# A change to a kernel

A Trainium2 kernel in raw Bass. Each change is traced through the code before it is run; then its result is given, and at the end why.

## The inputs

The reference program's inputs, by name, type and shape:

~~~text
L0_attn_x: float32 [2, 1024, 256]
L0_attn_wq: float32 [256, 256]
L0_attn_wk: float32 [256, 256]
L0_attn_wv: float32 [256, 256]
L0_attn_wo: float32 [256, 256]
L0_attn_fq1_w: float32 [16, 16]
L0_attn_fq1_b: float32 [16]
L0_attn_fq2_w: float32 [16, 16]
L0_attn_fq2_b: float32 [16]
L0_attn_fk1_w: float32 [16, 16]
L0_attn_fk1_b: float32 [16]
L0_attn_fk2_w: float32 [16, 16]
L0_attn_fk2_b: float32 [16]
L0_attn_norm_w: float32 [16]
L0_ffn_ln1_w: float32 [256]
L0_ffn_wq: float32 [256, 2048]
L0_ffn_wk: float32 [256, 512]
L0_ffn_wv: float32 [256, 512]
L0_ffn_wo: float32 [2048, 256]
L0_ffn_ln2_w: float32 [256]
L0_ffn_gate_w: float32 [256, 8]
L0_ffn_w1: float32 [8, 256, 1024]
L0_ffn_w2: float32 [8, 1024, 256]
L0_ffn_w3: float32 [8, 256, 1024]
~~~

## The kernel

This version passes the check below. Parts that the changes do not touch are left out, as marked.

~~~python
from contextlib import ExitStack
import concourse.bass as bass
from concourse import mybir
F32 = mybir.dt.float32
F32R = mybir.dt.float32r
BF16 = mybir.dt.bfloat16
U32 = mybir.dt.uint32
ALU = mybir.AluOpType
ACT = mybir.ActivationFunctionType
AX = mybir.AxisListType
P = 128
D = 256
KB = D // P
BATCH, SEQ = 2, 1024
NT = BATCH * SEQ // P
TB = SEQ // P
DK = 16
HB = P // DK
NH, NKV, DH = 32, 8, 64
G = NH // NKV
E, F = 8, 1024
FB = F // P
TOPK = 2
NS = TOPK * NT + E - 1
UR = 3
assert NS % UR == 0
RUN = NS // UR
HALF = SEQ // 2
# ... lines 29 to 35 stand in the diff
STEP_ITEM = ["H0", "H1", "H2", "V2", "F0", "F1", "F2", "V1"]
def item_of(t):
    n, ct = divmod(t, TB)
    kind, i = STEP_ITEM[ct]
# ... lines 40 to 58 left out
def build(nc, a, out):
    ctx = ExitStack()
    with ctx:
        def sb(name, shape, dt=F32):
            return ctx.enter_context(nc.sbuf_tensor(name, shape, dt))
        def wait_alone(engine, sem, value):
            value = engine.to_reg(value)
            engine.wait_ge(S("constants_ready"), NCONST)
            engine.wait_ge(sem, value)
        def turned_bank(t, k):
            return wide[:, 2 * t + k, :] if t < 2 else bank[2 * (t - 2) + k][:]
        def score_bank(t, h):
            if t % TB < TB // 2:
                return wide[:, h, :]
# ... lines 73 to 78 stand in the diff
        def S(name):
            if name not in sems:
                sems[name] = ctx.enter_context(nc.semaphore(name))
            return sems[name]
        bank = [ctx.enter_context(nc.psum_tensor(f"bank{i}", [P, 512], F32)) for i in range(4)]
        wide = ctx.enter_context(nc.psum_tensor("wide", [P, 4, 512], F32))
        x_all = sb("x_all", [P, NT, D])
        acc = sb("acc", [P, NT, D])
        rT_all = sb("rT_all", [P, KB, NT * P])
        wo2 = sb("wo2", [P, NKV, 2, D])
# ... lines 89 to 94 stand in the diff
        def part(at, n, pattern, **dims):
            return arena[:, at:at + n].rearrange(pattern, **dims)
        w_size = KB * F
        w1_e = [part((3 * u) * w_size, w_size, "p (k f) -> p k f", k=KB) for u in range(UR)]
        w3_e = [part((3 * u + 1) * w_size, w_size, "p (k f) -> p k f", k=KB) for u in range(UR)]
        w2_e = [part((3 * u + 2) * w_size, w_size, "p (f d) -> p f d", f=FB) for u in range(UR)]
        wnat = part(0, 4 * KB * D, "p (w k d) -> p w k d", w=4, k=KB)
        small = sb("small", [DK, 4 * DK + 5])
        rep = sb("rep", [DK, HB, DK])
        bd = sb("bd", [P, HB, DK])
        fdiagT = sb("fdiagT", [P, 4, HB, DK])
        wfeat = part(4 * KB * D, 4 * KB * D, "p (w k d) -> p w k d", w=4, k=KB)
        wvT = part(8 * KB * D, KB * D, "p (k d) -> p k d", k=KB)
        woT = part(9 * KB * D, KB * D, "p (k d) -> p k d", k=KB)
        smallr = sb("smallr", [P, 5])
        fbias = smallr[:, 0:4]
        normw = smallr[:, 4:5]
        fbias_q = sb("fbias_q", [P, 1])
        ln1 = sb("ln1", [P, KB])
        ln2 = sb("ln2", [P, KB])
# ... lines 115 to 122 stand in the diff
        def pair_tile(i):
            n = KB * BATCH * P
            return spare[:, i * n:(i + 1) * n].rearrange("p (k b c) -> p k b c", k=KB, b=BATCH)
        at = 14336
        def stage1(i):
            n = KB * BATCH * P
            return arena[:, at + i * n:at + (i + 1) * n]
        xn = stage1(0).rearrange("p (b d) -> p b d", b=BATCH)
        xnT = stage1(1).rearrange("p (k b c) -> p k b c", k=KB, b=BATCH)
        q1s = pair_tile(0)
        k1s = pair_tile(1)
        qT = pair_tile(2)
        kT = pair_tile(3)
        ktok = pair_tile(4)
        kvt = pair_tile(7)
        state = stage1(2).rearrange("p (k b c) -> p k b c", k=KB, b=BATCH)
        osq = pair_tile(5)
# ... lines 140 to 145 stand in the diff
        rstd = sb("rstd", [P, BATCH])
        aon = stage1(5).rearrange("p (b d) -> p b d", b=BATCH)
        rn = stage1(6).rearrange("p (b d) -> p b d", b=BATCH)
        ysum = sb("ysum", [P, BATCH])
        junk = stage1(7).rearrange("p (b d) -> p b d", b=BATCH)
        wq_g = sb("wq_g", [P, 2, KB, G * DH])
        wkv_g = sb("wkv_g", [P, 2, KB, 2 * DH])
        khi = sb("khi", [P, 3 * HALF], F32R)
# ... lines 154 to 157 left out
        probs = [part(i * G * SEQ, G * SEQ, "p (h m) -> p h m", h=G) for i in range(2)]
# ... lines 159 to 161 left out
        pT = [[part(2 * G * SEQ + (i * TB + m) * G * P, G * P, "p (o c) -> p (o c)", o=1) for m in range(TB)] for i in range(2)]
# ... lines 163 to 178 left out
        hrstd = sb("hrstd", [P, NT])
        hmean = sb("hmean", [P, NT, 2])
# ... lines 181 to 215 left out
        zeros = sb("zeros", [P, D])
# ... lines 217 to 222 left out
        xs = nc.dram_tensor("xs", (NS * P, D), F32, kind="Internal").ap()
# ... lines 224 to 278 left out
        def _(gp):
            nc.gpsimd.memset(ident[:], 0.0).then_inc(S("constants_ready"), 1)
            nc.gpsimd.memset(tri[:], 1.0).then_inc(S("constants_ready"), 1)
            nc.gpsimd.memset(headmask[:], 1.0).then_inc(S("constants_ready"), 1)
            nc.gpsimd.memset(eps[:], EPS).then_inc(S("constants_ready"), 1)
            nc.gpsimd.memset(neghalf[:], -0.5).then_inc(S("constants_ready"), 1)
            nc.gpsimd.iota(experts[:], [[1, E]], base=0, channel_multiplier=0,
                           allow_small_or_imprecise_dtypes=True).then_inc(S("constants_ready"), 1)
            nc.gpsimd.iota(hundreds[:], [[P, NT]], base=0, channel_multiplier=0,
                           allow_small_or_imprecise_dtypes=True).then_inc(S("constants_ready"), 1)
            nc.gpsimd.iota(slotno[:], [[1, NS]], base=0, channel_multiplier=0,
                           allow_small_or_imprecise_dtypes=True).then_inc(S("constants_ready"), 1)
            nc.gpsimd.memset(ones[:], 1.0).then_inc(S("constants_ready"), 1)
            nc.gpsimd.memset(zeros[:], 0.0).then_inc(S("constants_ready"), 1)
            nc.gpsimd.memset(restart[:], 1.0).then_inc(S("constants_ready"), 1)
            nc.gpsimd.memset(change[:], 0.0).then_inc(S("constants_ready"), 1)
            nc.gpsimd.memset(starts[:], 0.0).then_inc(S("constants_ready"), 1)
            gp.wait_ge(S("constants_ready"), 13)
            nc.gpsimd.affine_select(out=ident[:], in_=ident[:], compare_op=ALU.not_equal, fill=1.0, base=0,
                                    pattern=[[-1, P]], channel_multiplier=1).then_inc(S("constants_ready"), 1)
            nc.gpsimd.affine_select(out=tri[:], in_=tri[:], compare_op=ALU.is_ge, fill=0.0, base=0,
                                    pattern=[[1, P]], channel_multiplier=-1).then_inc(S("constants_ready"), 1)
            nc.gpsimd.affine_select(out=headmask[:], in_=headmask[:], compare_op=ALU.is_ge, fill=0.0, base=0,
                                    pattern=[[-DK, HB]], channel_multiplier=1).then_inc(S("constants_ready"), 1)
            nc.gpsimd.memset(restart[:, :, 0:1], 0.0).then_inc(S("constants_ready"), 1)
            nc.gpsimd.memset(starts[:, 0:NS:RUN], 1.0).then_inc(S("constants_ready"), 1)
            gp.wait_ge(S("constants_ready"), 18)
            nc.gpsimd.affine_select(out=headmask[:], in_=headmask[:], compare_op=ALU.is_ge, fill=0.0, base=DK - 1,
                                    pattern=[[DK, HB]], channel_multiplier=-1).then_inc(S("constants_ready"), 1)
# ... lines 308 to 315 stand in the diff
            def x_power(part):
                gp.wait_ge(S("ve_x"), part + 1)
# ... lines 318 to 341 stand in the diff
                gp.wait_ge(S("khi_ready"), i + 1)
                if i:
                    gp.wait_ge(S("k_doubled"), i)
                nc.gpsimd.tensor_copy(khi[DH:P, cols], khi[0:DH, cols]).then_inc(S("khi_doubled"), 1)
                gp.wait_ge(S("khi_doubled"), i + 1)
                gp.wait_ge(S("klo_ready"), i + 1)
                nc.gpsimd.tensor_copy(klo[DH:P, cols], klo[0:DH, cols]).then_inc(S("k_doubled"), 1)
            gp.wait_ge(S("rT_ready"), TB)
            nc.gpsimd.memset(causal, 0.0).then_inc(S("causal_cleared"), 1)
            gp.wait_ge(S("causal_cleared"), 1)
            nc.gpsimd.affine_select(out=causal[:, SEQ - P:SEQ], in_=causal[:, SEQ - P:SEQ], compare_op=ALU.is_ge, fill=MASKED, base=0,
                                    pattern=[[-1, P]], channel_multiplier=1).then_inc(S("causal_ready"), 1)
            gp.wait_ge(S("causal_ready"), 1)
            double(0, 0)
            doubled = 1
            for t in range(TILES + 1):
                item = item_of(t - 1) if t else None
                if item and item[1] == 0:
                    if t > 1:
                        gp.wait_ge(S("rinv_spread"), t - 1)
                    double(item[0], item[2])
                    doubled += 1
                if t:
                    gp.wait_ge(S("k_doubled"), doubled)
                    gp.wait_ge(S("rinv_ready"), t)
                    nc.gpsimd.tensor_copy(spread[(t - 1) % 2].rearrange("p x (u d) -> p x u d", u=2),
                                          rinv[:, (t - 1) % 2].rearrange("p (u x o) -> p x u o", x=2, o=1).to_broadcast([P, 2, 2, DH])).then_inc(S("rinv_spread"), 1)
            gp.wait_ge(S("k_doubled"), 2 * NSEQ)
            power(0, NT, hrstd[:], hve[:], "ve_h", "rstd_h")
            gp.wait_ge(S("t_ready"), 1)
            gp.wait_ge(S("rows_known"), 1)
            gp.wait_ge(S("xs_zeroed"), 16)
# ... lines 374 to 378 left out
            with gp.Fori(0, NS // UR) as it:
                for u in range(UR):
                    gp.wait_ge(S(f"y_ready{u}"), it + 1)
                    gp.dma_start(ys_v[:, bass.ds(it + u * RUN, 1)].rearrange("p o d -> p (o d)"), y_sb[u][:]).then_inc(S(f"ys_stored{u}"), 16)
            for u in range(UR):
                gp.wait_ge(S(f"ys_stored{u}"), 16 * (NS // UR))
            for t in range(NT):
                for k in range(TOPK):
                    nc.gpsimd.indirect_dma_start(out=yg[:, t, k], out_offset=None, in_=ys,
                                                 in_offset=bass.IndirectOffsetOnAxis(ap=rowi[:, k, t:t + 1], axis=0)).then_inc(S(f"gathered{t // 4}"), 16)
        @block.scalar
        def _(act):
            act.dma_start(x_all[:], a["L0_attn_x"].rearrange("b (t p) d -> p (b t) d", p=P)).then_inc(S("x_loaded"), 16)
            act.wait_ge(S("small_psum"), 1)
            nc.scalar.copy(smallr[:], bank[3][:, 4 * DK:4 * DK + 5]).then_inc(S("smallr_ready"), 1)
            act.wait_ge(S("smallr_ready"), 1)
            nc.scalar.activation(fbias_q[:], smallr[:, 0:1], ACT.Copy, scale=DK ** -0.5).then_inc(S("fbias_q_ready"), 1)
            act.wait_ge(S("fbias_q_ready"), 1)
            act.wait_ge(S("wT_psum"), 1)
            nc.scalar.copy(wvT, bank[2][:].rearrange("p (k d) -> p k d", k=KB)).then_inc(S("wT_ready"), 1)
            act.wait_ge(S("wT_psum"), 2)
            nc.scalar.activation(woT, bank[3][:].rearrange("p (k d) -> p k d", k=KB), ACT.Copy, scale=normw).then_inc(S("wT_ready"), 1)
            for n in range(4):
                act.wait_ge(S("wfeat_psum"), n + 1)
# ... lines 403 to 475 stand in the diff
                    return
                at = place_in_half(n, half)
                src = bank_of(item)
                act.wait_ge(S("projected"), n * 6 + half * 3 + i + 1)
                if i == 0:
                    nc.scalar.copy(khi[0:DH, at:at + HALF], src[0:DH]).then_inc(S("khi_ready"), 1)
                    nc.scalar.copy(vT[:, half * HALF:(half + 1) * HALF], src[DH:P]).then_inc(S("vT_ready"), 1)
                else:
                    for u in range(2):
                        ins = nc.scalar.activation(qhl[0:DH, 2 * (i - 1) + u, at:at + HALF], src[u * DH:(u + 1) * DH], ACT.Copy, scale=DH ** -0.5)
                    ins.then_inc(S("qhi_ready"), 1)
            def exponent(t, h):
                w = (t % TB + 1) * P
                act.wait_ge(S("nmax_ready"), G * t + h + 1)
                nc.scalar.activation(probs[t % 2][:, h, 0:w], probs[t % 2][:, h, 0:w], ACT.Exp, bias=nmax[:, t % 2, h:h + 1], scale=-1.0,
                                     accum_out=rsum[:, t % 2, h:h + 1]).then_inc(S("exp_done"), 1)
            def evacuate_part(t, p):
                for m in third(t, p):
                    j = blocks_before(t) + m
                    if j % 2 == 0:
                        act.wait_ge(S("pT_psum"), j + 1)
                        nc.scalar.copy(*turned_to(t, m)).then_inc(S("pT_even"), 1)
# ... lines 498 to 537 left out
            with act.Fori(0, NS // UR) as it:
                for u in range(UR):
# ... lines 540 to 547 left out
                    nc.scalar.copy(y_sb[u][:], bank[u][:, 0:D]).then_inc(S(f"y_ready{u}"), 1)
            for quarter in range(4):
                cols = slice(quarter * (NT // 4), (quarter + 1) * (NT // 4))
                act.wait_ge(S("mean_f"), quarter + 1)
                nc.scalar.activation(hve[:, cols], hmean[:, cols, 1], ACT.Sqrt, bias=eps[:, 0:1]).then_inc(S("std_f"), 1)
        @block.vector
        def _(v):
            v.wait_ge(S("constants_ready"), NCONST)
            v.wait_ge(S("small_psum"), 1)
            v.wait_ge(S("smallr_ready"), 1)
            for n in range(4):
                ins = nc.vector.tensor_tensor(fdiagT[:, n], bank[3][:, n * DK:(n + 1) * DK].rearrange("p (o e) -> p o e", o=1).to_broadcast([P, HB, DK]),
                                              headmask[:].rearrange("p (h o) -> p h o", o=1).to_broadcast([P, HB, DK]), ALU.mult)
            ins.then_inc(S("fdiag_ready"), 1)
            v.wait_ge(S("ln_loaded"), 16 * (2 * KB + 1))
            for k in range(KB):
                ins = nc.vector.tensor_scalar(gate[:, k], gate[:, k], ln2[:, k:k + 1], None, ALU.mult)
            ins.then_inc(S("gate_ready"), 1)
            v.wait_ge(S("x_loaded"), 16)
            def x_statistics(part):
                tiles = [i for i in range(NT) if (i % TB > 0) == part]
                for i in tiles:
                    ins = nc.vector.bn_stats(stf[:, i], x_all[:, i])
                ins.then_inc(S("ve_x_st"), 1)
                v.wait_ge(S("ve_x_st"), part + 1)
                for i in tiles:
                    ins = nc.vector.bn_aggr(hmean[:, i], stf[:, i])
# ... lines 575 to 674 stand in the diff
                src = bank_of(item)
                at = 0 if i == "V" else place_in_half(n, half)
                if i == "V":
                    v.wait_ge(S("v2_psum"), 2 * n + half + 1)
                    nc.vector.tensor_copy(vt[:, n % 2, half * TB // 2:(half + 1) * TB // 2], src[:, 0:TB // 2 * DH].rearrange("p (t d) -> p t d", d=DH)).then_inc(S("v2_ready"), 1)
                elif i == 0:
                    v.wait_ge(S("khi_ready"), n * 2 + half + 1)
                    v.wait_ge(S("vT_ready"), n * 2 + half + 1)
                    nc.vector.tensor_tensor(klo[0:DH, at:at + HALF], src[0:DH], khi[0:DH, at:at + HALF].bitcast(F32), ALU.subtract).then_inc(S("klo_ready"), 1)
                else:
                    v.wait_ge(S("qhi_ready"), n * 4 + half * 2 + i)
                    for u in range(2):
                        h = 2 * (i - 1) + u
                        ins = nc.vector.scalar_tensor_tensor(out=qhl[DH:P, h, at:at + HALF], in0=src[u * DH:(u + 1) * DH], scalar=DH ** -0.5,
                                                             in1=qhl[0:DH, h, at:at + HALF].bitcast(F32), op0=ALU.mult, op1=ALU.subtract)
                    ins.then_inc(S("qlo_ready"), 1)
            def maximum(t, h):
                w = (t % TB + 1) * P
                v.wait_ge(S("scores2"), G * t + h + 1)
                nc.vector.tensor_tensor_reduce(out=probs[t % 2][:, h, 0:w], in0=score_bank(t, h)[:, 0:w], in1=causal[:, SEQ - w:SEQ], scale=-1.0, scalar=-MASKED,
                                               op0=ALU.add, op1=ALU.min, accum_out=nmax[:, t % 2, h:h + 1]).then_inc(S("nmax_ready"), 1)
# ... lines 696 to 703 left out
            for t in range(TILES + 2):
# ... lines 705 to 725 left out
                if weighing:
                    n, ct = divmod(t - 2, TB)
                    v.wait_ge(S("proj2"), t - 1)
                    at = acc[:, n % BATCH * TB + ct]
# ... lines 730 to 810 left out
            for quarter in range(4):
# ... lines 812 to 827 left out
                nc.vector.reciprocal(hrstd[:, tiles[0]:tiles[-1] + 1], hve[:, tiles[0]:tiles[-1] + 1]).then_inc(S("rstd_f"), 1)
                v.wait_ge(S("rstd_f"), quarter + 1)
                for i in tiles:
                    nc.vector.tensor_scalar(acc[:, i], acc[:, i], hmean[:, i, 0:1], hrstd[:, i:i + 1], ALU.subtract, ALU.mult).then_inc(S("fn_ready"), 1)
                for i in tiles:
                    v.wait_ge(S("fn_ready"), i + 1)
                    nc.vector.tensor_tensor(x_all[:, i], x_all[:, i], acc[:, i], ALU.add).then_inc(S("out_ready"), 1)
        @block.tensor
        def _(pe):
            mm = nc.tensor.matmul
            pe.wait_ge(S("constants_ready"), NCONST)
            pe.wait_ge(S("small_loaded"), 16 * 9)
            mm(bank[3][:, 0:4 * DK + 5], rep[:].rearrange("p h e -> p (h e)"), small[:], start=True, stop=True).then_inc(S("small_psum"), 1)
# ... lines 841 to 848 left out
            for n in range(4):
                for k in range(KB):
                    for f in range(KB):
                        ins = mm(wide[:, n, (k * KB + f) * P:(k * KB + f + 1) * P], wnat[:, n // 2, f, k * P:(k + 1) * P],
                                 fdiagT[:, n].rearrange("p h e -> p (h e)"), start=True, stop=True)
# ... lines 854 to 860 stand in the diff
                            ins = nc.tensor.transpose(to[:, (k * BATCH + b) * P:(k * BATCH + b + 1) * P], src(k, b), ident[:])
                    ins.then_inc(S(given), 1)
                def feature(to, n, given):
                    for f in range(KB):
                        for k in range(KB):
# ... lines 866 to 878 stand in the diff
                        for m in range(3):
                            for j in range(4):
                                dst = bank[2][j * 32:(j + 1) * 32, (k * BATCH + b) * P:(k * BATCH + b + 1) * P]
# ... lines 882 to 924 stand in the diff
                    for b in range(BATCH):
                        for k in range(KB):
# ... lines 927 to 963 stand in the diff
                if i == "V":
                    pe.wait_ge(S("v2_ready"), 2 * n + half + 1)
                elif i == 0:
# ... lines 967 to 976 left out
            def project(item):
# ... lines 978 to 991 left out
                for k in range(KB):
                    w = wkv_g[:, g % 2, k] if i == 0 else wq_g[:, g % 2, k, (i - 1) * P:i * P]
                    at = b * SEQ + half * HALF
# ... lines 995 to 1005 left out
            def score(t, h):
                n, ct = divmod(t, TB)
                if ct == 0 and h == 0:
                    pe.wait_ge(S("k_doubled"), n * 2 + 1)
                    pe.wait_ge(S("qlo_ready"), n * 4 + 1)
                if ct == 0 and h == 2:
                    pe.wait_ge(S("qlo_ready"), n * 4 + 2)
                if ct == TB // 2 and h == 0:
                    pe.wait_ge(S("k_doubled"), n * 2 + 2)
                    pe.wait_ge(S("qlo_ready"), n * 4 + 4)
                if t:
                    pe.wait_ge(S("nmax_ready"), scores_read(t, h))
                w = (ct + 1) * P
                at = place_in_half(n, ct >= TB // 2) + ct % (TB // 2) * P
                q = qhl[:, h, at:at + P]
                for half in range(1 if w <= HALF else 2):
                    lo, cols = place_in_half(n, half), min(w - half * HALF, HALF)
                    dst = score_bank(t, h)[:, half * HALF:half * HALF + cols]
                    mm(dst, q, khi[:, lo:lo + cols], start=True, stop=False)
                    ins = mm(dst, q, klo[:, lo:lo + cols], start=False, stop=True)
                ins.then_inc(S("scores2"), 1)
# ... lines 1027 to 1146 left out
~~~

## The check

Each version is built for the chip and then run in the instruction-level simulator with its race detector on. The run must end, and the outputs must be finite and agree with the reference within bounds. A version can fail by a data race, a semaphore race, a deadlock, NaN or inf, wrong values, a read of memory that it has not written, or a refusal by the build. The simulator fills memory that was never written with NaN and refuses most reads of bytes that still belong to an earlier tile. The race detector takes semaphore waits and drains, with what follows from them, as order. Queue order serves between TensorE's matmuls and transposes, except in the row-tile case below; on another engine it does not order a compute instruction's write after an earlier compute instruction's read, whatever the distance. It also counts as data races, when nothing orders them, two engines on one PSUM bank and 32-partition quadrant, reads included; two matmuls from different row tiles of one tiling mode into one bank and quadrant; and two Pool instructions in which different Q7 cores both read or both write the same 16 partitions, the cores being counted from each operand's start partition. A wait on an engine's compute instruction covers its earlier compute instructions. Most reads of SBUF or PSUM bytes last written under another tensor's name are refused, padding included.

## Change 1, to the kernel above

~~~diff
--- before.py
+++ after.py
@@ -29,7 +29,9 @@
 PAIRS = TB * (TB + 1) // 2
 EPS = 1e-5
 MASKED = -1e30
-NCONST = 23
+NCONST = 25
+ROWS = 4
+HR = HB // ROWS
 ROUTED = 13
 NSEQ = NKV * BATCH
 TILES = NSEQ * TB
@@ -73,6 +75,8 @@
             return wide[:, 2 * (h % 2):2 * (h % 2) + 2, :].rearrange("p a b -> p (a b)")
         def x_pairs(x, s):
             return x[:].rearrange("p (b t) d -> p b t d", b=BATCH)[:, :, bass.ds(s, 1)].rearrange("p b o d -> p b (o d)")
+        def x_pairs_of(x, s):
+            return x[:].rearrange("p (b t) -> p b t", b=BATCH)[:, :, s:s + 1]
         def x_part(x, part):
             return x[:].rearrange("p (b t) -> p b t", b=BATCH)[:, :, 1:TB] if part else x[:].rearrange("p (b t) -> p b t", b=BATCH)[:, :, 0:1]
         sems = {}
@@ -89,6 +93,8 @@
         ident = sb("ident", [P, P])
         tri = sb("tri", [P, P])
         headmask = sb("headmask", [P, HB])
+        rowmask = sb("rowmask", [P, HR])
+        rowpairs = sb("rowpairs", [P, 2 * HR])
         experts = sb("experts", [P, E])
         neghalf = sb("neghalf", [P, 1])
         arena = sb("arena", [P, UR * 3 * KB * F])
@@ -115,8 +121,9 @@
         gate = sb("gate", [P, KB, E])
         at = 10 * KB * D
         n = KB * BATCH * HB * P
-        qx = part(at, n, "p (k b h c) -> p k b h c", k=KB, b=BATCH, h=HB)
-        sm = part(at + n, n, "p (k b h c) -> p k b h c", k=KB, b=BATCH, h=HB)
+        qx = part(at, n // ROWS, "p (k b h c) -> p k b h c", k=KB, b=BATCH, h=HR)
+        aos = part(at + n // ROWS, BATCH * D, "p (b d) -> p b d", b=BATCH)
+        sm = part(at + n, n, "p (k j b h c) -> p k j b h c", k=KB, j=ROWS, b=BATCH, h=HR)
         vp = part(at + 2 * n, BATCH * 2 * D, "p (b j c e) -> p b j c e", b=BATCH, c=4, e=DK)
         vpad = part(at + 2 * n, BATCH * 2 * D, "p (b k j r e) -> p b k j r e", b=BATCH, k=KB, r=2, e=2 * DK)
         spare = wo2[:].rearrange("p g j d -> p (g j d)")
@@ -140,6 +147,7 @@
         orstd = stage1(3)
         oms = stage1(4)
         onT = pair_tile(6)
+        xnmr = sb("xnmr", [P, NT])
         st6 = sb("st6", [P, BATCH, 6])
         mv = sb("mv", [P, BATCH, 2])
         ve = sb("ve", [P, BATCH])
@@ -308,8 +316,11 @@
             nc.gpsimd.tensor_copy(rep[:], ident[0:DK, 0:DK].rearrange("p (o e) -> p o e", o=1).to_broadcast([DK, HB, DK])).then_inc(S("constants_ready"), 1)
             nc.gpsimd.memset(vp[:], 0.0).then_inc(S("constants_ready"), 1)
             nc.gpsimd.memset(state[:], 0.0).then_inc(S("constants_ready"), 1)
+            gp.wait_ge(S("constants_ready"), NCONST - 3)
+            nc.gpsimd.tensor_scalar(bd[:], headmask[:].rearrange("p (h o) -> p h o", o=1).to_broadcast([P, HB, DK]), 1.0 / DK, None, ALU.mult).then_inc(S("constants_ready"), 1)
+            nc.gpsimd.tensor_tensor(rowpairs[:], headmask[:, 0:2 * HR], headmask[:, 2 * HR:4 * HR], ALU.add).then_inc(S("constants_ready"), 1)
             gp.wait_ge(S("constants_ready"), NCONST - 1)
-            nc.gpsimd.tensor_scalar(bd[:], headmask[:].rearrange("p (h o) -> p h o", o=1).to_broadcast([P, HB, DK]), 1.0 / DK, None, ALU.mult).then_inc(S("constants_ready"), 1)
+            nc.gpsimd.tensor_tensor(rowmask[:], rowpairs[:, 0:HR], rowpairs[:, HR:2 * HR], ALU.add).then_inc(S("constants_ready"), 1)
             def power(i, n, dst, src, asked, given):
                 gp.wait_ge(S(asked), i + 1)
                 nc.gpsimd.tensor_tensor(dst, src, neghalf[:].to_broadcast([P, n]), ALU.pow).then_inc(S(given), 1)
@@ -318,24 +329,29 @@
                 dst = x_part(hrstd, part)
                 nc.gpsimd.tensor_tensor(dst, x_part(hve, part), neghalf[:].rearrange("p (o t) -> p o t", o=1).to_broadcast(dst.shape), ALU.pow).then_inc(S("rstd_x"), 1)
             x_power(0)
-            def pair_step(s, front, back):
+            def pair_step(s):
+                front, mid, back = s < TB, 1 <= s <= TB, 2 <= s <= TB + 1
+                if back:
+                    power(s - 2, BATCH, rstd[:], ve[:], "ve_ao", "rstd_ao")
+                    gp.wait_ge(S("aon_ready"), s - 1)
+                    xb = x_pairs(x_all, s - 2)
+                    nc.gpsimd.tensor_tensor(xb, xb, aon, ALU.add).then_inc(S("x1_ready"), 1)
+                if mid and s < TB:
+                    gp.wait_ge(S("o_psum"), s)
+                    gp.wait_ge(S("kvt_ready"), s)
+                    nc.gpsimd.tensor_tensor(state, state, kvt, ALU.add).then_inc(S("state_ready"), 1)
                 if front:
                     gp.wait_ge(S("qT_ready"), s + 1)
-                    if front and back:
-                        gp.wait_ge(S("scores1"), 4 * s)
-                    for b in range(BATCH):
-                        nc.gpsimd.tensor_tensor(qx[:, 0, b], qT[:, 0, b:b + 1, :].to_broadcast([P, HB, P]),
-                                                headmask[:].rearrange("p (h o) -> p h o", o=1).to_broadcast([P, HB, P]),
-                                                ALU.mult).then_inc(S("qx0_ready"), 1)
+                    if s:
+                        gp.wait_ge(S("scores1"), 2 * s - 1)
+                    nc.gpsimd.tensor_tensor(qx[:, 0].rearrange("p b h c -> p h b c"), qT[:, 0].rearrange("p (o b) c -> p o b c", o=1).to_broadcast([P, HR, BATCH, P]),
+                                            rowmask[:].rearrange("p (h o q) -> p h o q", o=1, q=1).to_broadcast([P, HR, BATCH, P]), ALU.mult).then_inc(S("qx0_ready"), 1)
                 if back:
-                    for name in ("ao", "x1", "y"):
-                        power(s - 1, BATCH, rstd[:], ve[:], "ve_" + name, "rstd_" + name)
-            pair_step(0, True, False)
+                    power(s - 2, BATCH, rstd[:], ve[:], "ve_x1", "rstd_x1")
+                    power(s - 2, BATCH, rstd[:], ve[:], "ve_y", "rstd_y")
             x_power(1)
-            with gp.Fori(1, TB) as s:
-                pair_step(s, True, True)
-            pair_step(TB, False, True)
-            gp.dma_start(xs.rearrange("(s p) d -> p s d", p=P), zeros[:].rearrange("p (o d) -> p o d", o=1).to_broadcast([P, NS, D])).then_inc(S("xs_zeroed"), 16)
+            for s in range(TB + 2):
+                pair_step(s)
             def double(n, half):
                 i = n * 2 + half
                 cols = slice(place_in_half(n, half), place_in_half(n, half) + HALF)
@@ -403,73 +419,88 @@
                 nc.scalar.copy(wfeat[:, n], wide[:, n, :].rearrange("p (k d) -> p k d", k=KB)).then_inc(S("wfeat_ready"), 1)
             def whole(x):
                 return x.rearrange("p k b c -> p (k b c)")
-            def pair_step(s, front, back):
+            def normal_x(s):
+                act.wait_ge(S("xnmr_ready"), 1 if s == 0 else 2)
+                if s:
+                    act.wait_ge(S("xnT_psum"), s)
+                xt, nmrs, stds = x_pairs(x_all, s), x_pairs_of(xnmr, s), x_pairs_of(hrstd, s)
+                for b in range(BATCH):
+                    ins = nc.scalar.activation(xn[:, b], xt[:, b], ACT.Identity, scale=stds[:, b], bias=nmrs[:, b])
+                ins.then_inc(S("xn_ready"), 1)
+            def pair_step(s):
+                front, mid, back, last = s < TB, 1 <= s <= TB, 2 <= s <= TB + 1, 3 <= s
                 if front:
                     act.wait_ge(S("xnT_psum"), s + 1)
-                    if back:
+                    if s:
                         act.wait_ge(S("v_psum"), s)
                     nc.scalar.copy(whole(xnT[:]), bank[3][:]).then_inc(S("xnT_ready"), 1)
-                if back:
+                if last:
+                    act.wait_ge(S("rT_psum"), s - 2)
+                    for k in range(KB):
+                        ins = nc.scalar.activation(rT_all[:, k].rearrange("p (b t c) -> p b t c", b=BATCH, t=TB)[:, :, s - 3],
+                                                   bank[1][:, k * BATCH * P:(k + 1) * BATCH * P].rearrange("p (b c) -> p b c", b=BATCH), ACT.Copy, scale=ln1[:, k:k + 1])
+                    ins.then_inc(S("rT_ready"), 1)
+                if front:
+                    act.wait_ge(S("q1_psum"), s + 1)
+                    if s:
+                        act.wait_ge(S("qT_ready"), s)
+                    nc.scalar.activation(whole(q1s), bank[0][:], ACT.Identity, bias=fbias_q[:, 0:1], scale=DK ** -0.5).then_inc(S("q1_ready"), 1)
+                if mid:
                     act.wait_ge(S("o_psum"), s)
-                    if front:
+                    if s > 1:
                         act.wait_ge(S("oms_psum"), s - 1)
                     nc.scalar.activation(whole(osq), bank[2][:], ACT.Square).then_inc(S("osq_ready"), 1)
-                if front:
-                    act.wait_ge(S("q1_psum"), s + 1)
-                    if back:
-                        act.wait_ge(S("qT_ready"), s)
-                    nc.scalar.activation(whole(q1s), bank[0][:], ACT.Identity, bias=fbias_q[:, 0:1], scale=DK ** -0.5).then_inc(S("q1_ready"), 1)
-                if back:
                     act.wait_ge(S("oms_psum"), s)
-                    if front:
+                    if s > 1:
                         act.wait_ge(S("orstd_ready"), s - 1)
                     nc.scalar.activation(oms[:], bank[3][:], ACT.Sqrt, bias=eps[:, 0:1]).then_inc(S("oms_ready"), 1)
                 if front:
+                    act.wait_ge(S("qT_ready"), s + 1)
+                    if s:
+                        act.wait_ge(S("scores1"), 2 * s)
+                    for h in range(HR):
+                        ins = nc.scalar.activation(qx[:, 1, :, h], qT[:, 1], ACT.Copy, scale=rowmask[:, h:h + 1])
+                    ins.then_inc(S("qx1_ready"), 1)
                     act.wait_ge(S("k1_psum"), s + 1)
-                    if back:
+                    if s:
                         act.wait_ge(S("kT_ready"), s)
                     nc.scalar.activation(whole(k1s), bank[0][:], ACT.Identity, bias=fbias[:, 2:3]).then_inc(S("k1_ready"), 1)
-                    act.wait_ge(S("qT_ready"), s + 1)
-                    if back:
-                        act.wait_ge(S("scores1"), 4 * s)
-                    for h in range(HB):
-                        ins = nc.scalar.activation(qx[:, 1, :, h], qT[:, 1], ACT.Copy, scale=headmask[:, h:h + 1])
-                    ins.then_inc(S("qx1_ready"), 1)
                     act.wait_ge(S("v_psum"), s + 1)
-                    if back:
+                    if s:
                         act.wait_ge(S("kv_psum"), s)
+                        act.wait_ge(S("o_psum"), s)
                     for b in range(BATCH):
                         ins = nc.scalar.copy(vp[:, b, :, 0:4:3], bank[3][:, b * D:(b + 1) * D].rearrange("p (j r e) -> p j r e", r=2, e=DK))
                     ins.then_inc(S("v_ready"), 1)
                     act.wait_ge(S("ktok_psum"), s + 1)
                     nc.scalar.copy(whole(ktok), bank[1][:]).then_inc(S("ktok_ready"), 1)
                 if back:
-                    tile = x_pairs(acc, s - 1)
-                    act.wait_ge(S("y_ready"), s)
-                    if front:
-                        act.wait_ge(S("yss_ready"), s - 1)
+                    tile = x_pairs(acc, s - 2)
+                    act.wait_ge(S("y_ready"), s - 1)
                     for b in range(BATCH):
                         ins = nc.scalar.activation(junk[:, b], tile[:, b], ACT.Square, accum_out=ysum[:, b:b + 1])
                     ins.then_inc(S("yss_ready"), 1)
-                    wait_alone(act, S("rstd_y"), s)
-                    if front:
-                        act.wait_ge(S("rT_psum"), s - 1)
+                if mid:
+                    act.wait_ge(S("ao_psum"), s)
+                    if s > 1:
+                        act.wait_ge(S("aon_ready"), s - 1)
+                    nc.scalar.copy(aos, bank[0][:].rearrange("p (b d) -> p b d", b=BATCH)).then_inc(S("aos_ready"), 1)
+                if s + 1 < TB:
+                    normal_x(s + 1)
+                if back:
+                    act.wait_ge(S("rstd_y"), s - 1)
+                    if last:
+                        act.wait_ge(S("rT_psum"), s - 2)
                     for b in range(BATCH):
                         ins = nc.scalar.activation(rn[:, b], tile[:, b], ACT.Copy, scale=rstd[:, b:b + 1])
                     ins.then_inc(S("r_ready"), 1)
-                    act.wait_ge(S("rT_psum"), s)
-                    for k in range(KB):
-                        ins = nc.scalar.activation(rT_all[:, k].rearrange("p (b t c) -> p b t c", b=BATCH, t=TB)[:, :, bass.ds(s - 1, 1)].rearrange("p b o c -> p b (o c)"),
-                                                   bank[1][:, k * BATCH * P:(k + 1) * BATCH * P].rearrange("p (b c) -> p b c", b=BATCH), ACT.Copy, scale=ln1[:, k:k + 1])
-                    ins.then_inc(S("rT_ready"), 1)
             act.wait_ge(S("constants_ready"), NCONST)
             nc.scalar.activation(junk[:, 0, 0:1], eps[:], ACT.Sqrt).then_inc(S("sqrt_loaded"), 1)
             act.wait_ge(S("sqrt_loaded"), 1)
             act.wait_ge(S("ln_loaded"), 16 * (2 * KB + 1))
-            pair_step(0, True, False)
-            with act.Fori(1, TB) as s:
-                pair_step(s, True, True)
-            pair_step(TB, False, True)
+            normal_x(0)
+            for s in range(TB + 3):
+                pair_step(s)
             def evacuate(item):
                 n, i, half = item
                 if i == "V":
@@ -575,100 +606,89 @@
                 ins.then_inc(S("ve_x_mv"), 1)
                 v.wait_ge(S("ve_x_mv"), part + 1)
                 nc.vector.tensor_scalar(x_part(hve, part), x_part(hmean[:, :, 1], part), EPS, None, ALU.add).then_inc(S("ve_x"), 1)
+            def x_shift(part):
+                v.wait_ge(S("rstd_x"), part + 1)
+                nc.vector.scalar_tensor_tensor(out=x_part(xnmr, part), in0=x_part(hmean[:, :, 0], part), scalar=-1.0, in1=x_part(hrstd, part),
+                                               op0=ALU.mult, op1=ALU.mult).then_inc(S("xnmr_ready"), 1)
             x_statistics(0)
-            v.wait_ge(S("rstd_x"), 1)
+            x_shift(0)
+            x_statistics(1)
+            x_shift(1)
             def variance(i, src, name):
                 for b in range(BATCH):
                     ins = nc.vector.bn_stats(st6[:, b], src[:, b])
                 ins.then_inc(S(f"ve_{name}_st"), 1)
-                wait_alone(v, S(f"ve_{name}_st"), i)
+                v.wait_ge(S(f"ve_{name}_st"), i)
                 for b in range(BATCH):
                     ins = nc.vector.bn_aggr(mv[:, b], st6[:, b])
                 ins.then_inc(S(f"ve_{name}_mv"), 1)
                 v.wait_ge(S(f"ve_{name}_mv"), i)
                 nc.vector.tensor_scalar(ve[:], mv[:, :, 1], EPS, None, ALU.add).then_inc(S("ve_" + name), 1)
-            def pair_step(s, front, back):
-                def mask(half):
-                    v.wait_ge(S("scores1"), 4 * s + half + 1)
-                    nc.vector.tensor_tensor(sm[:, half // 2, half % 2],
-                                            wide[:, 2 * (half % 2):2 * (half % 2) + 2].rearrange("p a (h c) -> p (a h) c", c=P),
-                                            tri[:].rearrange("p (o c) -> p o c", o=1).to_broadcast([P, HB, P]), ALU.mult).then_inc(S("sm_ready"), 1)
-                if front:
-                    xt, means, stds = x_pairs(x_all, s), x_pairs(hmean, s), hrstd[:].rearrange("p (b t) -> p b t", b=BATCH)[:, :, bass.ds(s, 1)]
-                    if back:
-                        v.wait_ge(S("xnT_psum"), s)
+            def mask(s, half):
+                k, jj = half // 2, half % 2
+                v.wait_ge(S("scores1"), 2 * s + k + 1)
+                nc.vector.tensor_tensor(sm[:, k, 2 * jj:2 * jj + 2].rearrange("p j b h c -> p (j b h) c"),
+                                        wide[:, 2 * jj:2 * jj + 2].rearrange("p a (h c) -> p (a h) c", c=P),
+                                        tri[:].rearrange("p (o c) -> p o c", o=1).to_broadcast([P, HB, P]), ALU.mult).then_inc(S("sm_ready"), 1)
+            def pair_step(s):
+                front, mid, back = s < TB, 1 <= s <= TB, 2 <= s <= TB + 1
+                halves = orstd[:].rearrange("p (k c) -> p k c", k=KB), oms[:].rearrange("p (k c) -> p k c", k=KB)
+                if mid:
+                    mask(s - 1, 2)
+                    mask(s - 1, 3)
+                if back:
+                    i = s - 1
+                    xb, yb = x_pairs(x_all, s - 2), x_pairs(acc, s - 2)
+                    v.wait_ge(S("aos_ready"), i)
+                    variance(i, aos, "ao")
+                    v.wait_ge(S("rstd_ao"), i)
                     for b in range(BATCH):
-                        ins = nc.vector.tensor_scalar(xn[:, b], xt[:, b], means[:, b, 0:1], stds[:, b], ALU.subtract, ALU.mult)
-                    ins.then_inc(S("xn_ready"), 1)
-                    if not back:
-                        x_statistics(1)
-                if back:
-                    v.wait_ge(S("o_psum"), s)
-                    v.wait_ge(S("kvt_ready"), s)
-                    nc.vector.tensor_tensor(state[:], state[:], kvt, ALU.add).then_inc(S("state_ready"), 1)
-                halves = orstd[:].rearrange("p (k c) -> p k c", k=KB), oms[:].rearrange("p (k c) -> p k c", k=KB)
-                if back:
-                    v.wait_ge(S("oms_ready"), s)
-                    nc.vector.reciprocal(halves[0][:, 0], halves[1][:, 0])
+                        ins = nc.vector.tensor_scalar(aon[:, b], aos[:, b], mv[:, b, 0:1], rstd[:, b:b + 1], ALU.subtract, ALU.mult)
+                    ins.then_inc(S("aon_ready"), 1)
                 if front:
                     v.wait_ge(S("q1_ready"), s + 1)
                     v.wait_ge(S("q2_psum"), s + 1)
                     nc.vector.scalar_tensor_tensor(out=whole(qT), in0=bank[1][:], scalar=fbias[:, 1:2], in1=whole(q1s),
                                                    op0=ALU.add, op1=ALU.mult).then_inc(S("qT_ready"), 1)
                 if back:
-                    nc.vector.reciprocal(halves[0][:, 1], halves[1][:, 1]).then_inc(S("orstd_ready"), 1)
-                    v.wait_ge(S("orstd_ready"), s)
-                    nc.vector.tensor_tensor(whole(onT), bank[2][:], orstd[:], ALU.mult).then_inc(S("onT_ready"), 1)
+                    v.wait_ge(S("x1_ready"), i)
+                    variance(i, xb, "x1")
+                if mid:
+                    v.wait_ge(S("oms_ready"), s)
+                    for k in range(KB):
+                        ins = nc.vector.reciprocal(halves[0][:, k], halves[1][:, k])
+                    ins.then_inc(S("orstd_ready"), 1)
                 if front:
                     v.wait_ge(S("k1_ready"), s + 1)
                     v.wait_ge(S("k2_psum"), s + 1)
                     nc.vector.scalar_tensor_tensor(out=whole(kT), in0=bank[1][:], scalar=fbias[:, 3:4], in1=whole(k1s),
                                                    op0=ALU.add, op1=ALU.mult).then_inc(S("kT_ready"), 1)
+                if mid:
+                    v.wait_ge(S("orstd_ready"), s)
+                    nc.vector.tensor_tensor(whole(onT), bank[2][:], orstd[:], ALU.mult).then_inc(S("onT_ready"), 1)
                 if back:
-                    xb, yb = x_pairs(x_all, s - 1), x_pairs(acc, s - 1)
-                    wait_alone(v, S("ao_psum"), s)
-                    ao = bank[0][:].rearrange("p (b d) -> p b d", b=BATCH)
-                    variance(s, ao, "ao")
-                if back:
-                    v.wait_ge(S("rstd_ao"), s)
-                    for b in range(BATCH):
-                        ins = nc.vector.tensor_scalar(aon[:, b], ao[:, b], mv[:, b, 0:1], rstd[:, b:b + 1], ALU.subtract, ALU.mult)
-                    ins.then_inc(S("aon_ready"), 1)
-                    v.wait_ge(S("aon_ready"), s)
-                    nc.vector.tensor_tensor(xb, xb, aon[:], ALU.add).then_inc(S("x1_ready"), 1)
-                    wait_alone(v, S("x1_ready"), s)
-                    variance(s, xb, "x1")
-                if front:
-                    mask(0)
-                if back:
-                    v.wait_ge(S("rstd_x1"), s)
+                    v.wait_ge(S("rstd_x1"), i)
                     for b in range(BATCH):
                         ins = nc.vector.tensor_scalar(yb[:, b], xb[:, b], mv[:, b, 0:1], rstd[:, b:b + 1], ALU.subtract, ALU.mult)
                     ins.then_inc(S("y_ready"), 1)
                 if front:
-                    mask(1)
+                    mask(s, 0)
+                    mask(s, 1)
                 if back:
-                    v.wait_ge(S("yss_ready"), s)
+                    v.wait_ge(S("yss_ready"), i)
                     nc.vector.tensor_scalar(ve[:], ysum[:], 1.0 / D, EPS, ALU.mult, ALU.add).then_inc(S("ve_y"), 1)
                 if front:
-                    mask(2)
-                if front:
                     v.wait_ge(S("kv_psum"), s + 1)
-                    if back:
+                    if s:
                         v.wait_ge(S("state_ready"), s)
                     nc.vector.tensor_tensor(kvt.rearrange("p k b (h e) -> p (k b) h e", h=HB),
                                             bank[2][:].rearrange("p (k h e) -> p k h e", k=KB * BATCH, h=HB),
                                             headmask[:].rearrange("p (o h q) -> p o h q", o=1, q=1).to_broadcast([P, KB * BATCH, HB, DK]),
                                             ALU.mult).then_inc(S("kvt_ready"), 1)
-                if front:
-                    mask(3)
             def whole(x):
                 return x.rearrange("p k b c -> p (k b c)")
-            pair_step(0, True, False)
-            v.wait_ge(S("rstd_x"), 2)
-            with v.Fori(1, TB) as s:
-                pair_step(s, True, True)
-            pair_step(TB, False, True)
+            for s in range(TB + 2):
+                pair_step(s)
             v.wait_ge(S("rT_psum"), TB)
             def low_part(item):
                 n, i, half = item
@@ -854,7 +874,7 @@
                 ins.then_inc(S("wfeat_psum"), 1)
             pe.wait_ge(S("wT_ready"), 2)
             pe.wait_ge(S("wfeat_ready"), 4)
-            def pair_step(s, front, back):
+            def pair_step(s, front, mid, last):
                 def turn(to, src, given):
                     for k in range(KB):
                         for b in range(BATCH):
@@ -866,13 +886,14 @@
                             ins = mm(to[:, f * BATCH * P:(f + 1) * BATCH * P], wfeat[:, n, k, f * P:(f + 1) * P],
                                      xnT[:, k].rearrange("p b c -> p (b c)"), start=(k == 0), stop=(k == KB - 1))
                     ins.then_inc(S(given), 1)
-                def score(half):
-                    k, b = half // 2, half % 2
-                    pe.wait_ge(S("qx0_ready" if k == 0 else "qx1_ready"), 2 * s + b + 1 if k == 0 else s + 1)
-                    if back or half >= 2:
-                        pe.wait_ge(S("sm_ready"), 4 * s + half - 1)
-                    for j in range(2):
-                        ins = mm(wide[:, 2 * b + j, :], kT[:, k, b], qx[:, k, b, j * 4:(j + 1) * 4].rearrange("p h c -> p (h c)"), start=True, stop=True)
+                def score(k):
+                    pe.wait_ge(S("qx0_ready" if k == 0 else "qx1_ready"), s + 1)
+                    if s or k:
+                        pe.wait_ge(S("sm_ready"), 4 * s + 2 * k)
+                    for b in range(BATCH):
+                        for j in range(ROWS):
+                            rows = slice(j * P // ROWS, (j + 1) * P // ROWS)
+                            ins = mm(wide[:, j, b * HR * P:(b + 1) * HR * P], kT[rows, k, b], qx[rows, k, b].rearrange("p h c -> p (h c)"), start=True, stop=True)
                     ins.then_inc(S("scores1"), 1)
                 def output(k):
                     for b in range(BATCH):
@@ -882,43 +903,57 @@
                                 if m == 0:
                                     mm(dst, state[:, k, b, j * 32:(j + 1) * 32], qT[:, k, b], start=True, stop=False)
                                 else:
-                                    ins = mm(dst, vpad[:, b, k, j, m - 1], sm[:, k, b, 2 * j + m - 1], start=False, stop=(m == 2))
+                                    ins = mm(dst, vpad[:, b, k, j, m - 1], sm[:, k, j, b, m - 1], start=False, stop=(m == 2))
                     return ins
-                if back:
+                if mid:
                     pe.wait_ge(S("sm_ready"), 4 * s - 2)
                     pe.wait_ge(S("v_ready"), s)
                     pe.wait_ge(S("kvt_ready"), s)
-                    if front:
+                    if s > 1:
                         pe.wait_ge(S("state_ready"), s - 1)
-                    else:
-                        pe.wait_ge(S("state_ready"), TB - 1)
                     output(0)
                 if front:
                     pe.wait_ge(S("xn_ready"), s + 1)
-                    if back:
+                    if s:
                         pe.wait_ge(S("v_ready"), s)
                     turn(bank[3], lambda k, b: xn[:, b, k * P:(k + 1) * P], "xnT_psum")
-                if back:
+                if last:
+                    pe.wait_ge(S("r_ready"), s - 2)
+                    if s <= TB:
+                        pe.wait_ge(S("ktok_ready"), s)
+                    turn(bank[1], lambda k, b: rn[:, b, k * P:(k + 1) * P], "rT_psum")
+                if front:
+                    pe.wait_ge(S("xnT_ready"), s + 1)
+                    if s > 1:
+                        pe.wait_ge(S("aos_ready"), s - 1)
+                    feature(bank[0], 0, "q1_psum")
+                if mid:
                     pe.wait_ge(S("sm_ready"), 4 * s)
                     output(1).then_inc(S("o_psum"), 1)
                 if front:
-                    pe.wait_ge(S("xnT_ready"), s + 1)
-                    if back:
-                        pe.wait_ge(S("aon_ready"), s - 1)
-                    feature(bank[0], 0, "q1_psum")
-                if back:
+                    if last:
+                        pe.wait_ge(S("rT_ready"), s - 2)
+                    if s:
+                        pe.wait_ge(S("ktok_ready"), s)
+                    feature(bank[1], 1, "q2_psum")
+                if mid:
                     pe.wait_ge(S("osq_ready"), s)
                     mm(bank[3][:], bd[:].rearrange("p h e -> p (h e)"), osq.rearrange("p k b c -> p (k b c)"), start=True, stop=True).then_inc(S("oms_psum"), 1)
-                if front:
-                    if back:
-                        pe.wait_ge(S("rT_ready"), s - 1)
-                    feature(bank[1], 1, "q2_psum")
                 if front:
                     pe.wait_ge(S("q1_ready"), s + 1)
                     feature(bank[0], 2, "k1_psum")
                     pe.wait_ge(S("qT_ready"), s + 1)
                     feature(bank[1], 3, "k2_psum")
-                if back:
+                    if mid:
+                        pe.wait_ge(S("oms_ready"), s)
+                    for b in range(BATCH):
+                        for k in range(KB):
+                            ins = mm(bank[3][:, b * D:(b + 1) * D], xnT[:, k, b], wvT[:, k], start=(k == 0), stop=(k == KB - 1))
+                    ins.then_inc(S("v_psum"), 1)
+                    pe.wait_ge(S("kT_ready"), s + 1)
+                    turn(bank[1], lambda k, b: kT[:, k, b], "ktok_psum")
+                    score(0)
+                if mid:
                     pe.wait_ge(S("onT_ready"), s)
                     if front:
                         pe.wait_ge(S("k1_ready"), s + 1)
@@ -927,37 +962,16 @@
                             ins = mm(bank[0][:, b * D:(b + 1) * D], onT[:, k, b], woT[:, k], start=(k == 0), stop=(k == KB - 1))
                     ins.then_inc(S("ao_psum"), 1)
                 if front:
-                    if back:
-                        pe.wait_ge(S("oms_ready"), s)
-                    for b in range(BATCH):
-                        for k in range(KB):
-                            ins = mm(bank[3][:, b * D:(b + 1) * D], xnT[:, k, b], wvT[:, k], start=(k == 0), stop=(k == KB - 1))
-                    ins.then_inc(S("v_psum"), 1)
-                if front:
-                    pe.wait_ge(S("kT_ready"), s + 1)
-                    turn(bank[1], lambda k, b: kT[:, k, b], "ktok_psum")
-                    score(0)
-                    score(1)
-                    score(2)
                     pe.wait_ge(S("ktok_ready"), s + 1)
                     pe.wait_ge(S("v_ready"), s + 1)
-                    if back:
-                        pe.wait_ge(S("onT_ready"), s)
                     for k in range(KB):
                         for b in range(BATCH):
                             ins = mm(bank[2][:, (k * BATCH + b) * P:(k * BATCH + b + 1) * P], ktok[:, k, b],
                                      vp[:, b, 4 * k:4 * (k + 1), 0:4:3], start=True, stop=True)
                     ins.then_inc(S("kv_psum"), 1)
-                    score(3)
-                if back:
-                    pe.wait_ge(S("r_ready"), s)
-                    if front:
-                        pe.wait_ge(S("ktok_ready"), s + 1)
-                    turn(bank[1], lambda k, b: rn[:, b, k * P:(k + 1) * P], "rT_psum")
-            pair_step(0, True, False)
-            with pe.Fori(1, TB) as s:
-                pair_step(s, True, True)
-            pair_step(TB, False, True)
+                    score(1)
+            for s in range(TB + 3):
+                pair_step(s, s < TB, 1 <= s <= TB, s >= 3)
             pe.wait_ge(S("rT_ready"), TB)
             def wait_taken(item):
                 n, i, half = item
~~~

### Trace

1. Hunks in order.
 - Constants: NCONST 23 to 25, ROWS=4, HR=2.
 - Helper `x_pairs_of`.
 - Tiles `rowmask` [P,2], `rowpairs` [P,4], `xnmr` [P,NT].
 - Arena: `qx` shrinks, `aos` enters, `sm` becomes k j b h c.
 - Pool constants: `bd`, `rowpairs`, `rowmask`.
 - Pool `pair_step`: takes the x1 and state adds, makes one qx0 product, drops the Fori and the `xs_zeroed` DMA.
 - Scalar: `normal_x`, reordered steps, `aos` copy, steps 0 to 10.
 - Vector: `x_shift`, `mask(s, half)`, reordered steps 0 to 9.
 - Tensor: row-tiled scores, `last` stage, reordered steps 0 to 10.

2. Constants. After `state` is cleared the count is 22 (the old code waited there for NCONST-1 = 22, which is the new NCONST-3). `bd` and `rowpairs` bring 24, the next wait is for 24, and `rowmask` brings 25. `rowpairs[c]` = headmask[c]+headmask[c+4]; `rowmask[h]` = rowpairs[h]+rowpairs[h+2], that is heads h, h+2, h+4, h+6. Closed.

3. Arena. at = 5120, n = 2·2·8·128 = 4096. `qx` holds 2·2·2·128 = 1024, at 5120..6144; `aos` 512, to 6656; `sm` 2·4·2·2·128 = 4096, at 9216..13312; `vp` 1024, to 14336, where stage1 starts. No overlap. The new separate tiles add under 100 bytes per partition.

4. Scores. Do different row tiles meet in one bank? Matmul j uses partitions 32j..32j+31 and writes `wide[:, j, b*256:(b+1)*256]`, so row tile j owns bank j. Both b values use the same row tile. Within rows j, `rowmask` h selects head 2j+h. `mask` reads banks 2jj, 2jj+1 as (a h) = 8 blocks and writes (j b h) = 8 blocks in the same order. `output` reads `sm[:, k, j, b, m - 1]`, head 2j+m-1. Values and banks agree. Bank reuse waits for sm_ready 4s+2k: for k=1, s=0, 2 masks; for k=0, s=1, 4 masks. Right.

5. Early progress. Step 0: PE gives xnT, q1, q2, k1, k2, v, ktok, score(0), kv, score(1); each wait meets a scalar or vector item earlier in that engine's step 0. Step 1: V starts with masks 2 and 3 (scores1 2), PE output(1) gets sm_ready 4, scalar osq gets o_psum 1, oms follows, V gives onT, PE gives ao, scalar gives aos_ready 1. Step 2: V waits aos_ready 1, Pool gives rstd_ao, then x1_ready 1; scalar squares y after y_ready 1; rstd_y 1 follows. Step 10: PE waits r_ready 8, given at scalar step 9, and scalar then gives rT_ready 8 = TB. No cycle in the pair loops.

6. State. Pool adds at steps 1..7 after o_psum s and kvt_ready s. V writes the next `kvt` after state_ready s. PE step 8 waits state_ready 7. The memset state serves step 1. Pool's read of its own earlier sum is covered, since kvt_ready s follows V's wait for state_ready s-1.

7. Normalised x. `xnmr` part 0 follows rstd_x 1, part 1 follows rstd_x 2; scalar waits for xnmr_ready 1 or 2. `xn` reuse waits xnT_psum s+1 for the write made in step s. Scalar's operands are [P,1] scale and bias. The Pool write of x_all for pair s-2 follows aon_ready, hence the whole chain from xn_ready. Closed.

8. `ysum`: scalar writes it again after y_ready for the next pair, and V's earlier read lies before that y instruction. A wait on an engine's compute instruction covers its earlier compute instructions. Closed.

9. `rstd` now serves pairs that overlap. Is Pool's `power(s - 2, BATCH, rstd[:], ve[:], "ve_ao", "rstd_ao")` ordered after scalar's read `scale=rstd[:, b:b + 1]` in `rn`? Take s=3. Pool waits ve_ao 2. V reaches ve_ao 2 in its step 3 after masks (scores1 6) and `v.wait_ge(S("aos_ready"), 2)`. Scalar gives aos_ready 2 in its step 2, then does `normal_x(3)`, then waits rstd_y 1 and reads rstd for pair 0. The aos_ready wait thus covers scalar only up to before that read. scores1 6 comes from PE step 2, which waits for scalar's v_ready 3, ktok_ready 3 and qx1_ready 3, all earlier than `rn`. r_ready 1 is waited by PE only in step 3, and nothing in V's step 3 before ve_ao 2 depends on it. Pool holds no wait on r_ready. The write and the read are unordered.

10. `ve` the same way. Pool's step 2 ends by reading `ve` for rstd_y 1. V's step 3 writes `ve` for ve_ao 2. V's waits between ve_y 1 and that write are kv_psum 3, state_ready 2, scores1 6, aos_ready 2, ve_ao_st and ve_ao_mv. Pool's contributions to these, state and qx0 of step 2, precede the rstd_y power in Pool's queue. rstd_y 1 is waited by scalar only after aos_ready 2. So V may overwrite `ve` while Pool still reads it: a second unordered pair, from step 3 and repeated to step 9.

11. The removed DMA. `gp.dma_start(xs.rearrange(...), zeros...)` was the printed increment of `xs_zeroed`; no added line gives it. The untouched `gp.wait_ge(S("xs_zeroed"), 16)` stays, after the attention part. On the printed lines it never passes, so Pool would stop there, long after the pair steps.

12. Ranking. Two faults hold on every schedule: the missing order on `rstd` and `ve`, present at pair step 3, and the stranded wait on `xs_zeroed`, reached only after the whole first stage and the attention tiles. The detector judges order by waits, so timing does not hide the first. The forecast is a data race on `rstd` or `ve` met first, with the deadlock as the next failure should the detector speak only at the end.

Verdict before the run: it fails with a data race (chance of passing: 2 in 100).

### Result

The version failed with a data race.

~~~text
RaceCondition: Single-core race (core 0)
WRITE(ve) without proper synchronization with prior op READ(ve) which is Pool instruction #41, but this WRITE is only synchronized with Pool instructions through #40.
Prior Instruction I-360 :  PL TensorTensor wait:S[ve_y]>=1 out=[dt.float32@rstd_set:[[2, 128], [1, 2]]] in=[dt.float32@ve_set:[[2, 128], [1, 2]], dt.float32@neghalf_set:[[1, 128], [0, 2]]] op=AluOpType.pow  update:S[rstd_y]++1
Current Instruction I-3941 : DVE TensorScalarPtr wait:S[ve_ao_mv]>=2 out=[dt.float32@ve_set:[[2, 128], [1, 2]]] in=[dt.float32@mv_set+1:[[4, 128], [2, 2]], 0.00001] op0=AluOpType.add reverse0=False op1=AluOpType.bypass reverse1=False apply_transpose=False is_tensor_scalar_addr=False is_scalar_tensor_tensor=False is_tensor_tensor_scan=False negate_second_output=False  update:S[ve_ao]++1
~~~

## Trying a fix

Step 10 of the trace found this fault: Pool instruction #41, for `S[rstd_y]`, reads `ve`, while the DVE write for `ve_ao`, after `S[ve_ao_mv]>=2`, is synchronized only through #40. Step 9's `rstd` pair and step 11's missing `xs_zeroed` increment need mending too.

~~~diff
--- before.py
+++ after.py
@@ -333,4 +333,6 @@
                 front, mid, back = s < TB, 1 <= s <= TB, 2 <= s <= TB + 1
                 if back:
+                    if s > 2:
+                        gp.wait_ge(S("r_ready"), s - 2)
                     power(s - 2, BATCH, rstd[:], ve[:], "ve_ao", "rstd_ao")
                     gp.wait_ge(S("aon_ready"), s - 1)
@@ -353,4 +355,5 @@
             for s in range(TB + 2):
                 pair_step(s)
+            gp.dma_start(xs.rearrange("(s p) d -> p s d", p=P), zeros[:].rearrange("p (o d) -> p o d", o=1).to_broadcast([P, NS, D])).then_inc(S("xs_zeroed"), 16)
             def double(n, half):
                 i = n * 2 + half
@@ -641,4 +644,6 @@
                     xb, yb = x_pairs(x_all, s - 2), x_pairs(acc, s - 2)
                     v.wait_ge(S("aos_ready"), i)
+                    if i > 1:
+                        v.wait_ge(S("rstd_y"), i - 1)
                     variance(i, aos, "ao")
                     v.wait_ge(S("rstd_ao"), i)
~~~

Before V rewrites `ve` for `ve_ao`, it waits for the previous pair's `rstd_y`; before Pool rewrites `rstd`, it waits for the previous pair's `r_ready`. Both increments belong to the preceding step and need nothing from the step that waits, so no cycle arises. The restored DMA supplies the 16 that `xs_zeroed` needs. The remaining risk is a fault that the early race hid, most likely where the arena passes to left-out attention lines. Chance of passing: 77 in 100.

The patched version passed the check.

The pass confirms the waits together: `rstd_y` now orders vector's rewrite of `ve`, `r_ready` orders Pool's rewrite of `rstd`, and the restored DMA feeds `xs_zeroed`. No hunk was tested alone, and the patched version was not run on a chip. The patch cures the faults and keeps the change, but gives up the next pair's overlap with those reads. A separate slot for each of the three uses would be another place to mend.

## Why change 1 failed

A scratch tile that is written again needs a wait, or a chain of waits, that joins its last reader on one engine to its next writer on another. Before the change that order came indirectly: scalar waited for `rstd_y`, PE waited for the following `r_ready` before its next step, and vector began `variance` only after the next `ao_psum`. The change moved the `r_ready` wait to PE's later `last` stage and gated vector on `aos_ready`.

The `xs_zeroed` wait follows another rule: a wait cannot pass when no remaining instruction gives the increments that it counts.

The Trainium skill's overview says engines run in parallel and only semaphores order them, so a chip has the hazard too; how often it would strike is not run.

The trace in hindsight. The forecast of a data race was right. Step 10 decided it and names the reported pair, `ve` at step 3; step 9 found the matching gap on `rstd`, which the message does not name but the patched version also orders. Step 5 is false in "each wait meets a scalar or vector item": `score(0)` waits for qx0_ready, which Pool gives in its step 0, and xn_ready 1 comes from scalar's `normal_x(0)`, before its step 0; no cycle follows. Step 11 rested on the printed lines holding every increment of xs_zeroed. The patched version restores that DMA after the pair loop; the hang itself was not run, since the race stopped the run first.

To carry over. When a step is split so that two pairs overlap across engines, follow every scratch tile that is written again (here `ve`, `rstd`) from its last reader to its next writer, and name the wait or chain of waits that joins them. Also list the increments lost with any removed lines, and look for the waits that still count them.
